# A change to a kernel

A Trainium2 kernel in Tile for eight cores. Each change is traced through the code before it is run; then its result is given, and at the end why.

## The reference

~~~python
import numpy as np
import jax
import jax.numpy as jnp
def _softmax(x, axis=-1):
    return jax.nn.softmax(x, axis=axis)
def _gelu(x):
    return jax.nn.gelu(x, approximate=True)
def _silu(x):
    return jax.nn.silu(x)
def _sigmoid(x):
    return jax.nn.sigmoid(x)
def _layernorm(x, axis=-1, eps=1e-05):
    m = jnp.mean(x, axis=axis, keepdims=True)
    v = jnp.var(x, axis=axis, keepdims=True)
    return (x - m) / jnp.sqrt(v + eps)
def _scatter_add(tgt, idx, src, axis=0):
    return tgt.at[idx].add(src)
def _segment_sum(src, seg, n):
    return jax.ops.segment_sum(src, seg, n)
kernel_name = 'mk_seq_preln_d1_jaxref_r8_18b121'
def setup_float32(seed: int=0):
    np.random.seed(seed)
    _w = jnp.asarray
    def _L0_attn_setup():
        import jax, jax.numpy as jnp
        import numpy as np
        NUM_HEADS = 16
        D_MODEL = 128
        D_K = D_MODEL // NUM_HEADS
        MAX_SEQ_LEN = 512
        ROPE_BASE = 10000.0
        BATCH = 2
        SEQ_LEN = 256
        def _rope_tables(seq_len, d_k, base=ROPE_BASE):
            theta = 1.0 / base ** (jnp.arange(0, d_k, 2, dtype=jnp.float32) / d_k)
            m = jnp.arange(seq_len, dtype=jnp.float32)
            m_theta = jnp.outer(m, theta)
            ang = jnp.concatenate([m_theta, m_theta], axis=-1)
            return (jnp.cos(ang), jnp.sin(ang))
        def _apply_rope(x, cos, sin):
            d2 = x.shape[-1] // 2
            x1, x2 = (x[..., :d2], x[..., d2:])
            x_flip = jnp.concatenate([-x2, x1], axis=-1)
            return x * cos + x_flip * sin
        key = jax.random.key(0)
        kx, kq, kk, kv, ko = jax.random.split(key, 5)
        s = 1.0 / np.sqrt(D_MODEL)
        x = jax.random.normal(kx, (BATCH, SEQ_LEN, D_MODEL), dtype=jnp.float32)
        W_Q = jax.random.uniform(kq, (D_MODEL, D_MODEL), jnp.float32, -s, s)
        W_K = jax.random.uniform(kk, (D_MODEL, D_MODEL), jnp.float32, -s, s)
        W_V = jax.random.uniform(kv, (D_MODEL, D_MODEL), jnp.float32, -s, s)
        W_O = jax.random.uniform(ko, (D_MODEL, D_MODEL), jnp.float32, -s, s)
        return {'x': x, 'W_Q': W_Q, 'W_K': W_K, 'W_V': W_V, 'W_O': W_O}
    _L0_attn_in = _L0_attn_setup()
    def _L0_ffn_setup():
        import jax, jax.numpy as jnp
        import numpy as np
        TOPK = 4
        key = jax.random.key(0)
        ks = jax.random.split(key, 9)
        B, T, D = (4, 256, 128)
        E, H = (32, 128)
        HS = H * TOPK
        s = lambda k, shape, fan: jax.random.normal(k, shape, dtype=jnp.float32) / np.sqrt(fan)
        return {'x': jax.random.normal(ks[0], (B, T, D), dtype=jnp.float32), 'router_w': s(ks[1], (E, D), D), 'router_bias': jnp.zeros((E,), dtype=jnp.float32), 'gate_w': s(ks[2], (E, H, D), D), 'up_w': s(ks[3], (E, H, D), D), 'down_w': s(ks[4], (E, D, H), H), 'sgate_w': s(ks[5], (HS, D), D), 'sup_w': s(ks[6], (HS, D), D), 'sdown_w': s(ks[7], (D, HS), HS)}
    _L0_ffn_in = _L0_ffn_setup()
    _d = {'L0_attn_x': _L0_attn_in['x'], 'L0_attn_W_Q': _L0_attn_in['W_Q'], 'L0_attn_W_K': _L0_attn_in['W_K'], 'L0_attn_W_V': _L0_attn_in['W_V'], 'L0_attn_W_O': _L0_attn_in['W_O'], 'L0_ffn_router_w': _L0_ffn_in['router_w'], 'L0_ffn_router_bias': _L0_ffn_in['router_bias'], 'L0_ffn_gate_w': _L0_ffn_in['gate_w'], 'L0_ffn_up_w': _L0_ffn_in['up_w'], 'L0_ffn_down_w': _L0_ffn_in['down_w'], 'L0_ffn_sgate_w': _L0_ffn_in['sgate_w'], 'L0_ffn_sup_w': _L0_ffn_in['sup_w'], 'L0_ffn_sdown_w': _L0_ffn_in['sdown_w']}
    _x0 = _d['L0_attn_x']
    _d['L0_attn_x'] = jax.random.normal(jax.random.fold_in(jax.random.key(0), 1), (1, 2048, 128), dtype=_x0.dtype)
    del _x0
    return _d
def reference_float32(L0_attn_x, L0_attn_W_Q, L0_attn_W_K, L0_attn_W_V, L0_attn_W_O, L0_ffn_router_w, L0_ffn_router_bias, L0_ffn_gate_w, L0_ffn_up_w, L0_ffn_down_w, L0_ffn_sgate_w, L0_ffn_sup_w, L0_ffn_sdown_w):
    def _L0_attn_ref(x, W_Q, W_K, W_V, W_O):
        import jax, jax.numpy as jnp
        import numpy as np
        NUM_HEADS = 16
        D_MODEL = 128
        D_K = D_MODEL // NUM_HEADS
        MAX_SEQ_LEN = 512
        ROPE_BASE = 10000.0
        BATCH = 2
        SEQ_LEN = 256
        def _rope_tables(seq_len, d_k, base=ROPE_BASE):
            theta = 1.0 / base ** (jnp.arange(0, d_k, 2, dtype=jnp.float32) / d_k)
            m = jnp.arange(seq_len, dtype=jnp.float32)
            m_theta = jnp.outer(m, theta)
            ang = jnp.concatenate([m_theta, m_theta], axis=-1)
            return (jnp.cos(ang), jnp.sin(ang))
        def _apply_rope(x, cos, sin):
            d2 = x.shape[-1] // 2
            x1, x2 = (x[..., :d2], x[..., d2:])
            x_flip = jnp.concatenate([-x2, x1], axis=-1)
            return x * cos + x_flip * sin
        B, S, _ = x.shape
        def proj(W):
            y = jnp.einsum('bsd,ed->bse', x, W)
            return y.reshape(B, S, NUM_HEADS, D_K).transpose(0, 2, 1, 3)
        Q, K, V = (proj(W_Q), proj(W_K), proj(W_V))
        cos, sin = _rope_tables(S, D_K)
        Q = _apply_rope(Q, cos, sin)
        K = _apply_rope(K, cos, sin)
        scores = jnp.einsum('bhsd,bhtd->bhst', Q, K) / jnp.sqrt(jnp.float32(D_K))
        causal = jnp.tril(jnp.ones((S, S), dtype=bool))
        scores = jnp.where(causal[None, None], scores, -jnp.inf)
        attn = jax.nn.softmax(scores, axis=-1)
        out = jnp.einsum('bhst,bhtd->bhsd', attn, V)
        out = out.transpose(0, 2, 1, 3).reshape(B, S, D_MODEL)
        return jnp.einsum('bsd,ed->bse', out, W_O)
    def _L0_ffn_ref(x, router_w, router_bias, gate_w, up_w, down_w, sgate_w, sup_w, sdown_w):
        import jax, jax.numpy as jnp
        import numpy as np
        TOPK = 4
        B, T, D = x.shape
        flat = x.reshape(B * T, D)
        logits = flat.astype(jnp.float32) @ router_w.T + router_bias
        scores = jax.nn.softmax(logits, axis=-1)
        topk_scores, topk_idx = jax.lax.top_k(scores, TOPK)
        topk_scores = topk_scores / jnp.clip(topk_scores.sum(axis=-1, keepdims=True), 1e-12, None)
        h = jax.nn.silu(jnp.einsum('nd,ehd->neh', flat, gate_w)) * jnp.einsum('nd,ehd->neh', flat, up_w)
        expert_out = jnp.einsum('neh,edh->ned', h, down_w)
        sel = jnp.take_along_axis(expert_out, topk_idx[:, :, None], axis=1)
        out = (sel * topk_scores.astype(flat.dtype)[:, :, None]).sum(axis=1)
        out = out + jax.nn.silu(flat @ sgate_w.T) * (flat @ sup_w.T) @ sdown_w.T
        return out.reshape(B, T, D)
    x = L0_attn_x
    x = x + _L0_attn_ref(_layernorm(x, axis=-1), L0_attn_W_Q, L0_attn_W_K, L0_attn_W_V, L0_attn_W_O)
    x = x + _L0_ffn_ref(_layernorm(x, axis=-1), L0_ffn_router_w, L0_ffn_router_bias, L0_ffn_gate_w, L0_ffn_up_w, L0_ffn_down_w, L0_ffn_sgate_w, L0_ffn_sup_w, L0_ffn_sdown_w)
    return x
_drawn_inputs = setup_float32
def setup_float32(seed=0):
    import zlib
    import numpy as np
    out = dict(_drawn_inputs(seed))
    spreads = {'L0_ffn_router_bias': (0.0, 0.1)}
    factors = {'L0_attn_W_Q': 2.961, 'L0_attn_W_K': 2.758}
    for name, (base, spread) in spreads.items():
        noise = np.random.default_rng([zlib.crc32(name.encode()), seed]).standard_normal(out[name].shape)
        drawn = base * np.exp(spread * noise) if base else spread * noise
        out[name] = jnp.asarray(drawn.astype(out[name].dtype))
    for name, factor in factors.items():
        out[name] = (out[name] * factor).astype(out[name].dtype)
    return out
def setup_inputs():
    return {k: jnp.asarray(v).astype(jnp.bfloat16) for k, v in setup_float32(0).items()}
def reference(**inputs):
    out = reference_float32(**{k: v.astype(jnp.float32) for k, v in inputs.items()})
    return jax.tree.map(lambda v: v.astype(jnp.bfloat16), out)
~~~

## The kernel

This version passes the check below. Parts that the changes do not touch are left out, as marked.

~~~python
import numpy as np
import ml_dtypes
from concourse import mybir, bass
AF = mybir.ActivationFunctionType
ALU = mybir.AluOpType
AX = mybir.AxisListType
BF = mybir.dt.bfloat16
F32 = mybir.dt.float32
I32 = mybir.dt.int32
N_CORES = 8
S = 2048
D = 128
NH = 16
DK = 8
E = 32
SCALE = float(1.0 / np.sqrt(np.float32(DK)))
EPS = 1e-5
MAGIC = float(0x5F3759DF)
NBF = ml_dtypes.bfloat16
def input_shard_spec():
    return {}
def _tables():
# ... lines 23 to 28 left out
    cosf = np.tile(cos, (NH, 1))
    sinf = np.tile(sin, (NH, 1))
# ... lines 31 to 62 left out
THR = 255.5
G_BLOCKS = [[0, 1], [2, 3, 4, 5], [6, 7, 8, 9], [10, 11, 12, 13], [14, 15]]
TILES = {"A1": (0, 128), "A2": (128, 64), "B": (192, 64)}
def kernel(tc, ins, outs):
# ... lines 67 to 80 left out
    with (
        tc.tile_pool(name="cst", bufs=1) as cst,
        tc.tile_pool(name="wrk", bufs=2) as wrk,
        tc.tile_pool(name="pp", bufs=5) as ppool,
        tc.tile_pool(name="psS", bufs=2, space=bass.MemoryType.PSUM) as psS,
        tc.tile_pool(name="psM", bufs=2, space=bass.MemoryType.PSUM) as psM,
        tc.tile_pool(name="dr", bufs=2, space=bass.MemoryType.DRAM) as drp,
        tc.tile_pool(name="psO", bufs=2, space=bass.MemoryType.PSUM) as psO,
    ):
        def ps2():
            return psS.tile([128, 2, 512], F32, name="S", tag="S")
        def ps1():
            return psM.tile([128, 512], F32, name="M", tag="M")
        def ps1b():
            return psM.tile([128, 1024], BF, name="Mb", tag="M")
        xg = []
        for gi, bl in enumerate(G_BLOCKS):
            nb = len(bl) + (2 if gi == 0 else 0)
            xg.append(cst.tile([128, nb, D], BF, name=f"x{gi}"))
        c1 = cst.tile([128, 848], BF, name="c1")
        rqm = cst.tile([128, 640], BF, name="rqm")
        wqkv = cst.tile([128, 4, D], BF, name="wqkv")
# ... lines 103 to 119 left out
        for gi, bl in enumerate(G_BLOCKS):
            if gi == 0:
                continue
            t0 = bl[0] * 128
            n = len(bl) * 128
            r = cst.tile([128, 2, n], BF, name=f"rk{gi}")
            nc.sync.dma_start(out=xg[gi][:], in_=x[t0:t0 + n, :].rearrange("(t p) d -> p t d", p=128))
# ... lines 127 to 129 left out
        for nm, (q0, T) in TILES.items():
            if nm == "A1":
                xo[nm] = xg[0][:, 0, :]
            else:
                xt_ = cst.tile([T, D], BF, name="xo" + nm)
                nc.sync.dma_start(out=xt_[:], in_=xown[:, q0:q0 + T, :].rearrange("o p d -> p (o d)"))
                xo[nm] = xt_[:]
        rwl = cst.tile([32, D], BF, name="rwl")
        nc.sync.dma_start(out=rwl[:], in_=rw)
        rbb = cst.tile([128, E], BF, name="rbb")
        nc.sync.dma_start(out=rbb[:], in_=rb.unsqueeze(0).to_broadcast([128, E]))
        gT = cst.tile([128, E, 128], BF, name="gT")
        uT = cst.tile([128, E, 128], BF, name="uT")
        dT = cst.tile([128, E, 128], BF, name="dT")
        sgT = cst.tile([128, 4, 128], BF, name="sgT")
        suT = cst.tile([128, 4, 128], BF, name="suT")
        sdT = cst.tile([128, 4, 128], BF, name="sdT")
        def dma_t(dst, src2d):
            nc.sync.dma_start_transpose(out=dst.rearrange("p e f -> p (e f)").unsqueeze(1), in_=src2d)
# ... lines 149 to 156 left out
        for gi, bl in enumerate(G_BLOCKS):
            v = cst.tile([128, len(bl), NH, 9], BF, name=f"vaug{gi}")
            nc.gpsimd.memset(v[:, :, :, 8:9], 1.0)
            vaug.append(v)
        zz = cst.tile([128, 512], BF, name="zz")
        nc.vector.memset(zz[:], 0.0)
        ones = cst.tile([128, 128], BF, name="ones")
        nc.gpsimd.memset(ones[:], 1.0)
        epst = cst.tile([128, 1], F32, name="epst")
        nc.vector.memset(epst[:], EPS)
        sel = cst.tile([32, E, 128], BF, name="sel")
        hmx = cst.tile([128, NH, 128], BF, name="hmx")
        nc.gpsimd.tensor_copy(out=hmx[:], in_=hm.unsqueeze(2).to_broadcast([128, NH, 128]))
        def newton_ops(src, n, tag, res):
            v = wrk.tile([128, n], F32, name="v" + tag)
            ib = wrk.tile([128, n], I32, name="ib" + tag)
            y0 = wrk.tile([128, n], F32, name="y0" + tag)
            ops = [lambda: nc.vector.tensor_scalar(out=v[:], in0=src, scalar1=EPS, scalar2=None, op0=ALU.add),
                   lambda: nc.vector.tensor_scalar(out=ib[:], in0=v[:].bitcast(I32), scalar1=1, scalar2=None, op0=ALU.logical_shift_right),
                   lambda: nc.vector.tensor_scalar(out=y0[:].bitcast(I32), in0=ib[:], scalar1=-1.0, scalar2=MAGIC, op0=ALU.mult, op1=ALU.add)]
            def it_ops(it, y):
                a = wrk.tile([128, n], F32, name=f"a{it}" + tag)
                b = wrk.tile([128, n], F32, name=f"b{it}" + tag)
                y2 = wrk.tile([128, n], F32, name=f"y{it + 1}" + tag)
                ops.append(lambda: nc.vector.tensor_tensor(out=a[:], in0=y[:], in1=y[:], op=ALU.mult))
                ops.append(lambda: nc.vector.scalar_tensor_tensor(out=b[:], in0=a[:], scalar=-0.5, in1=v[:], op0=ALU.mult, op1=ALU.mult))
                ops.append(lambda: nc.vector.scalar_tensor_tensor(out=y2[:], in0=b[:], scalar=1.5, in1=y[:], op0=ALU.add, op1=ALU.mult))
                return y2
            y1 = it_ops(0, y0)
            res["y" + tag] = it_ops(1, y1)
            return ops
        def zip_ops(a, b):
            for i in range(max(len(a), len(b))):
                if i < len(b):
                    b[i]()
                if i < len(a):
                    a[i]()
        def stats(mv, st, xt, idx, off):
            for k, i in enumerate(idx):
                nc.vector.bn_stats(out=st[:, off + k, :], in_=xt[:, i, :])
            for k, i in enumerate(idx):
                nc.vector.bn_aggr(out=mv[:, off + k, :], in_=st[:, off + k, :])
        xn = {gi: cst.tile([128, len(bl) + (2 if gi == 0 else 0), D], BF, name=f"xn{gi}") for gi, bl in enumerate(G_BLOCKS)}
        def lnst(xt, idx, tag):
            n = len(idx)
            st = wrk.tile([128, n, 6], F32, name="st" + tag)
            mv = wrk.tile([128, n, 2], F32, name="mv" + tag)
            stats(mv, st, xt, idx, 0)
            return mv
        def lnsd(mv, n, tag):
            sd = wrk.tile([128, n], F32, name="sd" + tag)
            nc.scalar.activation(out=sd[:], in_=mv[:, :, 1], func=AF.Sqrt, bias=epst[:])
            return sd
        def lnap(gi, idx, mv, sd, tag):
            r = wrk.tile([128, len(idx)], F32, name="r" + tag)
            nc.vector.reciprocal(out=r[:], in_=sd[:])
            for k, i in enumerate(idx):
                nc.vector.tensor_scalar(out=xn[gi][:, i, :], in0=xg[gi][:, i, :], scalar1=mv[:, k, 0:1], scalar2=r[:, k:k + 1], op0=ALU.subtract, op1=ALU.mult)
        kT = [cst.tile([128, len(bl) * 128], BF, name=f"kT{gi}") for gi, bl in enumerate(G_BLOCKS)]
        qm = {nm: cst.tile([128, NH, T], BF, name="qm" + nm) for nm, (q0, T) in TILES.items()}
        wT = cst.tile([128, 6, D], BF, name="wT")
        warm = cst.tile([128, 1], F32, name="warm")
        def transp(gi, idx, xT, eng):
            pt = ps1b()
            for k, i in enumerate(idx):
                nc.tensor.transpose(pt[:, k * 128:(k + 1) * 128], xn[gi][:, i, :], ident)
            if eng == "act":
                nc.scalar.copy(out=xT[:], in_=pt[:, 0:len(idx) * 128])
            else:
                nc.vector.tensor_copy(out=xT[:], in_=pt[:, 0:len(idx) * 128])
        def proj_rope(lw, a, rhs, tab, n, tag):
            pk = ps1()
            nc.tensor.matmul(pk[:, 0:n], lhsT=wT[:, lw + a, :], rhs=rhs, start=True, stop=True)
            t = wrk.tile([128, n], BF, name=f"t{a}" + tag)
            nc.vector.tensor_tensor(out=t[:], in0=tab[:, a, :], in1=pk[:, 0:n], op=ALU.mult)
            return t
        def proj_v(gi, xk, eng):
            nb = len(G_BLOCKS[gi])
            pv = ps1()
            for i in range(nb):
                nc.tensor.matmul(pv[:, i * 128:(i + 1) * 128], lhsT=xk[:, i * 128:(i + 1) * 128], rhs=wT[:, 4, :], start=True, stop=True)
            dst = vaug[gi][:, :, :, 0:8].rearrange("p b h d -> p (b h) d")
            srcv = pv[:, 0:nb * 128].rearrange("p (bh d) -> p bh d", d=8)
            if eng == "act":
                nc.scalar.copy(out=dst, in_=srcv)
            else:
                nc.vector.tensor_copy(out=dst, in_=srcv)
        mvr = cst.tile([128, 10, 2], F32, name="mvr")
        str_ = cst.tile([128, 10, 6], F32, name="str")
        goff = {2: 0, 3: 4, 4: 8}
        yr = {}
        def stat_ops(gi):
            ops = []
            n = len(G_BLOCKS[gi])
            for i in range(n):
                ops.append(lambda i=i: nc.vector.bn_stats(out=str_[:, goff[gi] + i, :], in_=xg[gi][:, i, :]))
            for i in range(n):
                ops.append(lambda i=i: nc.vector.bn_aggr(out=mvr[:, goff[gi] + i, :], in_=str_[:, goff[gi] + i, :]))
            return ops
        def rest_ln():
            for f in stat_ops(2):
                f()
            yield 1
            zip_ops(newton_ops(mvr[:, 0:4, 1], 4, "a", yr), stat_ops(3) + stat_ops(4))
            ready.add(2)
            yield 8
            zip_ops(newton_ops(mvr[:, 4:10, 1], 6, "b", yr), [])
            ready.add(3)
            ready.add(4)
            yield 1
        ready = set()
        def xn_rest(gi):
            for i in range(len(G_BLOCKS[gi])):
                k = goff[gi] + i
                nc.vector.tensor_scalar(out=xn[gi][:, i, :], in0=xg[gi][:, i, :], scalar1=mvr[:, k, 0:1], scalar2=(yr["ya"][:, k:k + 1] if gi == 2 else yr["yb"][:, k - 4:k - 3]), op0=ALU.subtract, op1=ALU.mult)
        done_groups = set()
        def group(gi):
            nb = len(G_BLOCKS[gi])
            kn = nb * 128
            tag = f"g{kn}"
            xT = wrk.tile([128, kn], BF, name="xT" + tag)
            if gi > 1:
                while gi not in ready:
                    yield 1
                xn_rest(gi)
                yield 2
            transp(gi, range(nb), xT, "dve")
            yield 1
            t0 = proj_rope(0, 0, xT[:], rk[gi], kn, tag)
            yield 1
            t1 = proj_rope(0, 1, xT[:], rk[gi], kn, tag)
            (nc.vector if gi == 1 else nc.gpsimd).tensor_tensor(out=kT[gi][:], in0=t0[:], in1=t1[:], op=ALU.add)
            yield 1
            proj_v(gi, xT[:], "dve")
            done_groups.add(gi)
        def blk(j):
            for gi, bl in enumerate(G_BLOCKS):
                if j in bl:
                    return gi, bl.index(j)
        def o_alloc():
            o = psO.tile([128, 512], F32, name="O", tag="O")
            nc.tensor.matmul(o[:], lhsT=zz[:, 0:128], rhs=zz[:], start=True, stop=True, skip_group_check=True)
            return o
        ob_of = {}
        def items_of(nm, js):
            q0, T = TILES[nm]
            return [(j, max(0, 16 * j - q0), 16 * j >= q0) for j in js]
# ... lines 304 to 326 left out
        def emit_E(s):
            ps, tot = s
            pt = ppool.tile([128, 2, 512], BF, name="P", tag="P")
            nc.scalar.activation(out=pt[:, :, 0:tot], in_=ps[:, :, 0:tot], func=AF.Exp, scale=SCALE)
            return pt
# ... lines 332 to 349 left out
        ob = {nm: cst.tile([T, D], BF, name="ob" + nm) for nm, (q0, T) in TILES.items()}
        fpay = cst.tile([1, 32], BF, name="fpay")
        fall = cst.tile([1, N_CORES, 32], BF, name="fall")
        st_ = {}
        def chain(nm, wt, af, ab):
            q0, T = TILES[nm]
            o, obase = ob_of[nm]
            oT = wrk.tile([128, 4 * T], BF, name="oT" + nm)
            nc.vector.tensor_copy(out=oT[:], in_=o[:, obase:obase + 4 * T])
            yield wt[0]
            pt = ab()
            for g in range(4):
                nc.tensor.transpose(pt[0:T, g * 128:(g + 1) * 128], oT[:, g * T:(g + 1) * T], ident)
            pv = pt[0:T, 0:512].rearrange("p (h r) -> p h r", r=32)
            rs = wrk.tile([T, NH], F32, name="rs" + nm)
            nc.vector.reciprocal(out=rs[:], in_=pv[:, :, 8])
            at = wrk.tile([T, NH, DK], BF, name="at" + nm)
            nc.vector.tensor_tensor(out=at[:], in0=pv[:, :, 0:8], in1=rs[:].unsqueeze(2).to_broadcast([T, NH, DK]), op=ALU.mult)
            good = wrk.tile([T, NH], F32, name="good" + nm)
            nc.gpsimd.tensor_scalar(out=good[:], in0=rs[:], scalar1=1e-25, scalar2=None, op0=ALU.is_ge)
            good2 = wrk.tile([T, NH], F32, name="goodb" + nm)
            nc.gpsimd.tensor_scalar(out=good2[:], in0=rs[:], scalar1=1e20, scalar2=None, op0=ALU.is_le)
            okq = cst.tile([T, NH], BF, name="okq" + nm)
            nc.gpsimd.tensor_tensor(out=okq[:], in0=good[:], in1=good2[:], op=ALU.mult)
            okt[nm] = okq
            yield from chain_rest(nm, at, wt, af, ab)
        okt = {}
        def chain_rest(nm, at, wt, af, ab):
# ... lines 378 to 381 left out
            aT = wrk.tile([128, T], BF, name="aT" + nm)
# ... lines 383 to 386 left out
            x1 = wrk.tile([T, D], F32, name="x1" + nm)
            nc.vector.tensor_tensor(out=x1[:], in0=xo[nm], in1=py[0:T, 0:128], op=ALU.add)
            st1 = wrk.tile([T, 6], F32, name="st1" + nm)
            nc.vector.bn_stats(out=st1[:], in_=x1[:])
            mv = wrk.tile([T, 2], F32, name="mv1" + nm)
            nc.vector.bn_aggr(out=mv[:], in_=st1[:])
            v = wrk.tile([T, 1], F32, name="vc" + nm)
            nc.vector.tensor_scalar(out=v[:], in0=mv[:, 1:2], scalar1=EPS, scalar2=None, op0=ALU.add)
            ib = wrk.tile([T, 1], I32, name="ic" + nm)
            nc.vector.tensor_scalar(out=ib[:], in0=v[:].bitcast(I32), scalar1=1, scalar2=None, op0=ALU.logical_shift_right)
            y = wrk.tile([T, 1], F32, name="yc" + nm)
            nc.vector.tensor_scalar(out=y[:].bitcast(I32), in0=ib[:], scalar1=-1.0, scalar2=MAGIC, op0=ALU.mult, op1=ALU.add)
            for it, c in ((0, -3.0), (1, -12.0)):
                a = wrk.tile([T, 1], F32, name=f"ac{it}" + nm)
                nc.vector.scalar_tensor_tensor(out=a[:], in0=y[:], scalar=v[:], in1=y[:], op0=ALU.mult, op1=ALU.mult)
                z = wrk.tile([T, 1], F32, name=f"zc{it}" + nm)
                nc.vector.scalar_tensor_tensor(out=z[:], in0=a[:], scalar=c, in1=y[:], op0=ALU.add, op1=ALU.mult)
                y = z
            xnc = wrk.tile([T, D], BF, name="xnc" + nm)
# ... lines 406 to 409 left out
            x2T = wrk.tile([128, T], BF, name="x2T" + nm)
            nc.vector.tensor_scalar(out=x2T[:], in0=pt3[:, 0:T], scalar1=0.0625, scalar2=None, op0=ALU.mult)
            st_[nm] = [x1, x2T, None]
            yield wt[4]
            pl = af()
            nc.tensor.matmul(pl[0:T, 0:E], lhsT=x2T[:], rhs=rwT[:], start=True, stop=True)
            lg = wrk.tile([T, E], F32, name="lg" + nm)
            nc.vector.tensor_tensor(out=lg[:], in0=rbb[0:T, :], in1=pl[0:T, 0:E], op=ALU.add)
            nmx = wrk.tile([T, 1], F32, name="nm" + nm)
            mx = wrk.tile([T, 8], F32, name="mx" + nm)
            nc.vector.max(out=mx[:], in_=lg[:])
            pe = wrk.tile([T, E], F32, name="pe" + nm)
            zs = wrk.tile([T, 1], F32, name="zs" + nm)
            if nm == "B":
                nc.vector.tensor_scalar(out=nmx[:], in0=mx[:, 0:1], scalar1=-0.5, scalar2=None, op0=ALU.mult)
                th = wrk.tile([T, E], F32, name="th" + nm)
                yield wt[5]
                nc.scalar.activation(out=th[:], in_=lg[:], func=AF.Tanh, bias=nmx[:], scale=0.5)
                den = wrk.tile([T, E], F32, name="den" + nm)
                nc.vector.tensor_scalar(out=den[:], in0=th[:], scalar1=-1.0, scalar2=1.0, op0=ALU.mult, op1=ALU.add)
                nc.vector.reciprocal(out=den[:], in_=den[:])
                nc.vector.scalar_tensor_tensor(out=pe[:], in0=th[:], scalar=1.0, in1=den[:], op0=ALU.add, op1=ALU.mult, accum_out=zs[:])
            else:
                nc.vector.tensor_scalar(out=nmx[:], in0=mx[:, 0:1], scalar1=-1.0, scalar2=None, op0=ALU.mult)
                yield wt[5]
                nc.scalar.activation(out=pe[:], in_=lg[:], func=AF.Exp, bias=nmx[:], accum_out=zs[:])
            pmk = wrk.tile([T, E], F32, name="pmk" + nm)
            s4 = wrk.tile([T, 1], F32, name="s4" + nm)
            nc.vector.scalar_tensor_tensor(out=pmk[:], in0=lg[:], scalar=mx[:, 3:4], in1=pe[:], op0=ALU.is_ge, op1=ALU.mult, accum_out=s4[:])
            dn = wrk.tile([T, 1], F32, name="dn" + nm)
            nc.vector.tensor_scalar(out=dn[:], in0=zs[:], scalar1=1e-12, scalar2=s4[:], op0=ALU.mult, op1=ALU.max)
            rd = wrk.tile([T, 1], F32, name="rd" + nm)
            nc.vector.reciprocal(out=rd[:], in_=dn[:])
            wg = wrk.tile([T, E], BF, name="wg" + nm)
            nc.vector.tensor_scalar(out=wg[:], in0=pmk[:], scalar1=rd[:], scalar2=None, op0=ALU.mult)
            yield wt[6]
            pw = ab()
            nc.tensor.transpose(pw[0:32, 0:T], wg[:], ident[0:T, 0:T])
            wgT = wrk.tile([32, T], BF, name="wgT" + nm)
            nc.vector.tensor_copy(out=wgT[:], in_=pw[0:32, 0:T])
            st_[nm][2] = wgT
            if nm == "B":
                return
            wd = drp.tile([E, T], BF, name="wd" + nm)
            nc.sync.dma_start(out=wd[:], in_=wgT[:])
            xw = cst.tile([128, E, T], BF, name="xw" + nm)
            wb = cst.tile([128, E, T], BF, name="wb" + nm, tag="wb" + nm)
            for hf in range(2):
                es = slice(hf * 16, hf * 16 + 16)
                nc.sync.dma_start(out=wb[:, es, :].rearrange("p e n -> p (e n)"), in_=wd[es, :].rearrange("e n -> (e n)").unsqueeze(0).to_broadcast([128, 16 * T]))
            yield 6
            for q in range(4):
                es = slice(q * 8, q * 8 + 8)
                eng = nc.gpsimd if q == 3 else nc.vector
                eng.tensor_tensor(out=xw[:, es, :], in0=x2T[:].unsqueeze(1).to_broadcast([128, 8, T]), in1=wb[:, es, :], op=ALU.mult)
            xwd[nm] = xw
        xwd = {}
        LST = [("s", e) for e in range(4)] + [("r", e) for e in range(E)]
        def wof(it):
            kind, e = it
            return (gT[:, e, :], uT[:, e, :], dT[:, e, :]) if kind == "r" else (sgT[:, e, :], suT[:, e, :], sdT[:, e, :])
        yac = {}
        def down(hh, sub):
            off = 0
            for nm, k in sub:
                T = TILES[nm][1]
                nc.tensor.matmul(yac[nm], lhsT=hh[:, off:off + T], rhs=wof(LST[k])[2], start=(k == 0), stop=(k == 35), skip_group_check=True)
                off += T
                if k == 35:
                    nc.vector.tensor_tensor(out=ob[nm][0:T, :], in0=st_[nm][0][:], in1=yac[nm], op=ALU.add)
        def pack(ents, width):
            res, cur, w = [], [], 0
            for nm, k in ents:
                T = TILES[nm][1]
                if w + T > width:
                    res.append(cur)
                    cur, w = [], 0
                cur.append((nm, k))
                w += T
            if cur:
                res.append(cur)
            return res
        sgof = {}
        def gate(pair, name):
            pg = ps2().rearrange("p a b -> p (a b)")
            off = 0
            sg = wrk.tile([128, 1024], BF, name="sgp", bufs=6)
            for nm, k in pair:
                T = TILES[nm][1]
                nc.tensor.matmul(pg[:, off:off + T], lhsT=wof(LST[k])[0], rhs=st_[nm][1][:], start=True, stop=True)
                sgof[(nm, k)] = (sg, off)
                off += T
            nc.scalar.activation(out=sg[:, 0:off], in_=pg[:, 0:off], func=AF.Silu)
        def up(ch, mode):
            pu = ps1()
            off = 0
            for nm, k in ch:
                T = TILES[nm][1]
                kind, e = LST[k]
                ur = xwd[nm][:, e, :] if kind == "r" else st_[nm][1][:]
                nc.tensor.matmul(pu[:, off:off + T], lhsT=wof(LST[k])[1], rhs=ur, start=True, stop=True)
                off += T
            sg, so = sgof[ch[0]]
            hh = wrk.tile([128, 512], BF, name="hh", bufs=6)
            if mode == "pool":
                uu = wrk.tile([128, 512], BF, name="uu", bufs=3)
                nc.scalar.copy(out=uu[:, 0:off], in_=pu[:, 0:off])
                nc.gpsimd.tensor_tensor(out=hh[:, 0:off], in0=sg[:, so:so + off], in1=uu[:, 0:off], op=ALU.mult)
            else:
                nc.vector.tensor_tensor(out=hh[:, 0:off], in0=sg[:, so:so + off], in1=pu[:, 0:off], op=ALU.mult)
            return hh, ch
        def weight_b(e0, n):
            T = 64
            x1, x2T, wgT = st_["B"]
            if "B" not in xwd:
                xwd["B"] = cst.tile([128, E, T], BF, name="xwB")
            pb = psO.tile([128, 512], F32, name="O", tag="O")
            for k in range(n):
                nc.tensor.matmul(pb[:, k * T:(k + 1) * T], lhsT=sel[:, e0 + k, :], rhs=wgT[:], start=True, stop=True)
            wb = wrk.tile([128, 512], BF, name="wbB", bufs=3)
            nc.scalar.copy(out=wb[:, 0:n * T], in_=pb[:, 0:n * T])
            nc.vector.tensor_tensor(out=xwd["B"][:, e0:e0 + n, :], in0=x2T[:].unsqueeze(1).to_broadcast([128, n, T]), in1=wb[:, 0:n * T].rearrange("p (e n) -> p e n", n=T), op=ALU.mult)
        every = {}
        ov = outs[0][:][0].rearrange("(i c) d -> i c d", c=N_CORES)
        def send(nms):
            shared = []
            for nm in nms:
                q0, T = TILES[nm]
                every[nm] = cst.tile([T, N_CORES, D], BF, name="ev" + nm)
                shared.append(every[nm][:])
            with tc.collective(replica_groups=[list(range(N_CORES))], shared_outs=shared, sems=len(nms)) as cc:
                for i, nm in enumerate(nms):
                    cc.remote_dma_broadcast_einops(every[nm][:], ob[nm][:], remote_sem=cc.sems[i], repeat="R p f -> S p R f")
                for i, nm in enumerate(nms):
                    cc.wait_inc(cc.sems[i], 16, acquire=[every[nm][:]])
            for nm in nms:
                q0, T = TILES[nm]
                nc.sync.dma_start(out=ov[q0:q0 + T], in_=every[nm][:])
        def local_flag():
            pf = ps1()
            for i, nm in enumerate(("A1", "A2", "B")):
                T = TILES[nm][1]
                nc.tensor.matmul(pf[:, 0:NH], lhsT=ones[0:T, :], rhs=okt[nm][:], start=(i == 0), stop=(i == 2))
            nc.vector.tensor_scalar(out=fpay[:, 0:NH], in0=pf[0:1, 0:NH], scalar1=THR, scalar2=None, op0=ALU.is_ge)
            nc.vector.tensor_scalar(out=fpay[:, NH:32], in0=pf[0:1, 0:NH], scalar1=THR, scalar2=None, op0=ALU.is_ge)
            with tc.collective(replica_groups=[list(range(N_CORES))], shared_outs=[fall[:]], sems=1) as cc:
                cc.remote_dma_broadcast_einops(fall[:], fpay[:], remote_sem=cc.sems[0], repeat="R p f -> S p R f")
                cc.wait_inc(cc.sems[0], 16, acquire=[fall[:]])
        def exact_attention(nm, mcol, pos):
            q0, T = TILES[nm]
            p0 = q0 % 128
            kidx = wrk.tile([T, S], F32, name="xs", bufs=1)
            nc.sync.dma_start(out=kidx[:], in_=kidx_d.to_broadcast([T, S]))
            mask = cst.tile([T, S], F32, name="xmask", tag="wbA1")
            nc.vector.tensor_scalar(out=mask[:], in0=kidx[:], scalar1=pos[0:T, mcol:mcol + 1], scalar2=-1e30, op0=ALU.is_gt, op1=ALU.mult)
            at = wrk.tile([T, NH, DK], BF, name="at" + nm)
            for h in range(NH):
                sm = wrk.tile([T, S], F32, name="xs", bufs=1)
                for half in range(2):
                    ps = ps2().rearrange("p a b -> p (a b)")
                    for jj in range(8):
                        gi, bi = blk(8 * half + jj)
                        nc.tensor.matmul(ps[0:T, jj * 128:(jj + 1) * 128], lhsT=qm[nm][:, h, :], rhs=kT[gi][:, bi * 128:(bi + 1) * 128], start=True, stop=True)
                    nc.vector.tensor_tensor(out=sm[:, half * 1024:(half + 1) * 1024], in0=mask[:, half * 1024:(half + 1) * 1024], in1=ps[0:T, :], op=ALU.add)
                nb = wrk.tile([T, 1], F32, name="xnb")
                nc.vector.tensor_reduce(out=nb[:], in_=sm[:], axis=AX.X, op=ALU.max)
                nb2 = wrk.tile([T, 1], F32, name="xnb2")
                nc.vector.tensor_scalar(out=nb2[:], in0=nb[:], scalar1=-SCALE, scalar2=None, op0=ALU.mult)
                pe = wrk.tile([T, S], BF, name="xp", bufs=1)
                zs = wrk.tile([T, 1], F32, name="xz")
                nc.scalar.activation(out=pe[:], in_=sm[:], func=AF.Exp, scale=SCALE, bias=nb2[:], accum_out=zs[:])
                rz = wrk.tile([T, 1], F32, name="xrz")
                nc.vector.reciprocal(out=rz[:], in_=zs[:])
                pT = wrk.tile([128, 16, T], BF, name="xpT", bufs=1)
                for r in range(4):
                    pt = ps1b()
                    for jj in range(4):
                        nc.tensor.transpose(pt[:, jj * T:(jj + 1) * T], pe[:, (4 * r + jj) * 128:(4 * r + jj + 1) * 128], ident[0:T, 0:T])
                    nc.vector.tensor_copy(out=pT[:, 4 * r:4 * r + 4, :], in_=pt[:, 0:4 * T].rearrange("p (a n) -> p a n", n=T))
                po = psO.tile([128, 512], F32, name="O", tag="O")
                for j in range(16):
                    gi, bi = blk(j)
                    nc.tensor.matmul(po[0:T, 0:DK], lhsT=pT[:, j, :], rhs=vaug[gi][:, bi, h, 0:8], start=(j == 0), stop=(j == 15))
                nc.vector.tensor_scalar(out=at[:, h, :], in0=po[0:T, 0:DK], scalar1=rz[:], scalar2=None, op0=ALU.mult)
            return at
        def fallback():
            pos = wrk.tile([128, 3], F32, name="xpos", bufs=1)
            pr = pos_d[bass.ds(pid, 1)].rearrange("o p t -> p (o t)")
            nc.sync.dma_start(out=pos[:, 0:2], in_=pr)
            nc.sync.dma_start(out=pos[0:64, 2:3], in_=pr[64:128, 1:2])
            for nm, mcol in (("A1", 0), ("A2", 1), ("B", 2)):
                T = TILES[nm][1]
                at = exact_attention(nm, mcol, pos)
                for _ in chain_rest(nm, at, (1,) * 7, ps1, ps1b):
                    pass
            yb = psO.tile([128, 512], F32, name="O", tag="O")
            yac["A1"] = yb[0:128, 0:128]
            yac["A2"] = yb[0:64, 128:256]
            yac["B"] = yb[0:64, 256:384]
            xwd.pop("B")
            for e0 in range(0, E, 8):
                weight_b(e0, 8)
            for nm in ("A1", "A2", "B"):
                for pr_ in pack([(nm, k) for k in range(36)], 1024):
                    gate(pr_, "x")
                    for ch in pack(pr_, 512):
                        down(*up(ch, "dve"))
            send(["A1", "A2", "B"])
        rwT = cst.tile([128, E], BF, name="rwT")
        def warm_pe(o, n, w=512):
            for _ in range(n):
                nc.tensor.matmul(o[:, 0:w], lhsT=zz[:, 0:128], rhs=zz[:, 0:w], start=False, stop=False, skip_group_check=True)
        EN = mybir.EngineType
        with tc.manual_schedule(engines={EN.PE, EN.Activation, EN.DVE}):
            o1 = o_alloc()
            o2 = o_alloc()
            ob_of["A1"] = (o1, 0)
            ob_of["A2"] = (o2, 0)
            ob_of["B"] = (o2, 256)
            warm_pe(o2, 5)
            mvk = lnst(xg[0], [2, 3], "k")
            sdk = lnsd(mvk, 2, "k")
            p = ps2()
            for i in range(2):
                nc.tensor.matmul(p[:, i, 0:256], lhsT=wqkv[:, i, :], rhs=pm, start=True, stop=True)
            lnap(0, [2, 3], mvk, sdk, "k")
            nc.scalar.copy(out=wT[:, 0:2, :].rearrange("p b d -> p (b d)"), in_=p[:, 0, 0:256])
            warm_pe(o2, 1)
            xTk = wrk.tile([128, 256], BF, name="xTk")
# ... lines 639 to 644 left out
            lnap(0, [0, 1], mvq, sdq, "q")
            nc.scalar.copy(out=wT[:, 2:4, :].rearrange("p b d -> p (b d)"), in_=p[:, 1, 0:256])
            pvo = ps2()
            for i in range(2):
                nc.tensor.matmul(pvo[:, i, 0:128], lhsT=wqkv[:, 2 + i, :], rhs=ident, start=True, stop=True)
            nc.scalar.copy(out=wT[:, 4:6, :], in_=pvo[:, :, 0:128])
            xTq = wrk.tile([128, 256], BF, name="xTq")
            warm_pe(o2, 3)
# ... lines 653 to 663 left out
            qT = wrk.tile([128, 256], BF, name="qT")
            nc.vector.tensor_tensor(out=qT[:], in0=tq0[:], in1=tq1[:], op=ALU.add)
            def q_heads(nm, h0, h1):
                q0, T = TILES[nm]
                nc.vector.tensor_tensor(out=qm[nm][:, h0:h1, :], in0=qT[:, q0:q0 + T].unsqueeze(1).to_broadcast([128, h1 - h0, T]), in1=hmx[:, h0:h1, 0:T], op=ALU.mult)
            q_heads("A1", 0, 8)
            q_heads("A1", 8, 16)
            us = []
            def U(nm, js):
                us.append((nm, js, 0))
                us.append((nm, js, 1))
            for nm, js in (("A1", [0]), ("A1", [1]), ("A2", [0, 1]), ("B", [0, 1]),
                           ("A1", [2]), ("A1", [3, 5]), ("A2", [2, 3]), ("A2", [4, 5]),
                           ("A1", [4, 6, 7]), ("A2", [6, 7]), ("A2", [8, 9]), ("B", [2, 3]), ("A2", [10, 11]),
                           ("B", [4, 5]), ("B", [6, 7]), ("B", [8, 9]), ("B", [10, 11]), ("B", [12, 13]), ("B", [14, 15])):
                U(nm, js)
            N = len(us)
            last = {}
            for i, u in enumerate(us):
                last[u[0]] = i
            S_ = {0: emit_S(us[0]), 1: emit_S(us[1])}
            lnap(1, [0, 1, 2, 3], mv1, sd1, "1")
            q_heads("A2", 0, 16)
            run_order = group(1)
            next(run_order)
            q_heads("B", 0, 16)
            def rwprep():
                p = ps1()
                nc.tensor.matmul(p[:, 0:E], lhsT=rwl[:], rhs=c1[0:32, 0:32], start=True, stop=True)
                nc.vector.tensor_copy(out=rwT[:], in_=p[:, 0:E])
                nc.gpsimd.tensor_copy(out=sel[:], in_=pm[0:32, 0:32].unsqueeze(2).to_broadcast([32, E, 128]))
                yield 1
            fill = []
            def run_fill():
                for f in list(fill):
                    if f[1] > 0:
                        f[1] -= 1
                    if f[1] == 0:
                        try:
                            f[1] = next(f[0])
                        except StopIteration:
                            fill.remove(f)
            def start(g):
                fill.append([g, 0])
            at = {0: [run_order], 1: [rest_ln()], 5: [group(2)], 14: [group(3), rwprep()], 20: [group(4)]}
            W = (1, 1, 1, 3, 1, 2, 2)
            for u in range(N):
                for g in at.get(u, []):
                    start(g)
                pt = emit_E(S_.pop(u))
                run_fill()
                if u + 2 < N:
                    for j in us[u + 2][1]:
                        while blk(j)[0] not in done_groups:
                            assert fill
                            run_fill()
                    S_[u + 2] = emit_S(us[u + 2])
                emit_PV(us[u], pt)
                for nm in ("A1", "A2"):
                    if last[nm] == u:
                        start(chain(nm, W, ps1, ps1b))
        with tc.manual_schedule(engines={EN.PE, EN.Activation}):
            ybank = psO.tile([128, 512], F32, name="O", tag="O")
            yac["A1"] = ybank[0:128, 0:128]
            yac["A2"] = ybank[0:64, 128:256]
            yac["B"] = ybank[0:64, 256:384]
            def bf():
                return psO.tile([128, 512], F32, name="O", tag="O")
            def bb():
                return psO.tile([128, 1024], BF, name="Ob", tag="O")
            cb = chain("B", (1, 2, 1, 5, 1, 1, 3), bf, bb)
            start(cb)
            run_fill()
            ents = [("A1", k) for k in range(36)] + [("A2", k) for k in range(36)]
            pairs = pack(ents, 1024)
            entb = [("B", k) for k in range(36)]
            pb_ = pack(entb, 1024)
            lag = []
            def push(h):
                lag.append(h)
                if len(lag) > 2:
                    down(*lag.pop(0))
            gate(pairs[0], "a")
            ci = 0
            nb = 0
            for i, pr in enumerate(pairs):
                if i + 1 < len(pairs):
                    gate(pairs[i + 1], "a")
                elif "B" in st_:
                    gate(pb_[0], "b")
                    nb = 1
                for ch in pack(pr, 512):
                    run_fill()
                    push(up(ch, "pool" if ci % 3 == 1 else "dve"))
                    ci += 1
            while fill:
                run_fill()
            weight_b(0, 4)
            local_flag()
            while nb < len(pb_):
                gate(pb_[nb], "b")
                nb += 1
            chs = pack(entb, 512)
            weight_b(4, 8)
            for i, ch in enumerate(chs):
                e = 12 + 8 * i
                if e < E:
                    weight_b(e, min(8, E - e))
                push(up(ch, "dve"))
            while lag:
                down(*lag.pop(0))
        send(["A1", "A2", "B"])
        fl = wrk.tile([128, 1], I32, name="flag")
        nc.vector.tensor_reduce(out=fl[0:1, :], in_=fall[:].rearrange("p r o -> p (r o)"), axis=AX.X, op=ALU.min)
        ok = nc.values_load(fl[0:1, 0:1], min_val=0, max_val=1)
        with tc.If(ok == 0):
            fallback()
~~~

## The check

Each version is built for the chip and then run in the instruction-level simulator with its race detector on. The run must end, and the outputs must be finite and agree with the reference within bounds. A version can fail by a data race, a semaphore race, a deadlock, NaN or inf, wrong values, a read of memory that it has not written, or a refusal by the build. The simulator fills memory that was never written with NaN and refuses most reads of bytes that still belong to an earlier tile. Tile gives a tile its slot at its first write; tiles of one tag take their slots in the order in which the code first writes them, while other ready work may be reordered; a deadlock over slots is found when the kernel is built.

## Change 1, to the kernel above

~~~diff
--- before.py
+++ after.py
@@ -165,7 +165,7 @@
         epst = cst.tile([128, 1], F32, name="epst")
         nc.vector.memset(epst[:], EPS)
         sel = cst.tile([32, E, 128], BF, name="sel")
-        hmx = cst.tile([128, NH, 128], BF, name="hmx")
+        hmx = cst.tile([128, NH, 128], BF, name="hmx", tag="hmx")
         nc.gpsimd.tensor_copy(out=hmx[:], in_=hm.unsqueeze(2).to_broadcast([128, NH, 128]))
         def newton_ops(src, n, tag, res):
             v = wrk.tile([128, n], F32, name="v" + tag)
@@ -500,17 +500,17 @@
                 sgof[(nm, k)] = (sg, off)
                 off += T
             nc.scalar.activation(out=sg[:, 0:off], in_=pg[:, 0:off], func=AF.Silu)
-        def up(ch, mode):
+        def up(ch, mode, raw=False):
             pu = ps1()
             off = 0
             for nm, k in ch:
                 T = TILES[nm][1]
                 kind, e = LST[k]
-                ur = xwd[nm][:, e, :] if kind == "r" else st_[nm][1][:]
+                ur = xwd[nm][:, e, :] if kind == "r" and not raw else st_[nm][1][:]
                 nc.tensor.matmul(pu[:, off:off + T], lhsT=wof(LST[k])[1], rhs=ur, start=True, stop=True)
                 off += T
             sg, so = sgof[ch[0]]
-            hh = wrk.tile([128, 512], BF, name="hh", bufs=6)
+            hh = cst.tile([128, 512], BF, name=f"tB{ch[0][1]}") if raw else wrk.tile([128, 512], BF, name="hh", bufs=6)
             if mode == "pool":
                 uu = wrk.tile([128, 512], BF, name="uu", bufs=3)
                 nc.scalar.copy(out=uu[:, 0:off], in_=pu[:, 0:off])
@@ -575,7 +575,7 @@
                 nc.vector.tensor_reduce(out=nb[:], in_=sm[:], axis=AX.X, op=ALU.max)
                 nb2 = wrk.tile([T, 1], F32, name="xnb2")
                 nc.vector.tensor_scalar(out=nb2[:], in0=nb[:], scalar1=-SCALE, scalar2=None, op0=ALU.mult)
-                pe = wrk.tile([T, S], BF, name="xp", bufs=1)
+                pe = cst.tile([T, S], BF, name="xp", tag="hmx")
                 zs = wrk.tile([T, 1], F32, name="xz")
                 nc.scalar.activation(out=pe[:], in_=sm[:], func=AF.Exp, scale=SCALE, bias=nb2[:], accum_out=zs[:])
                 rz = wrk.tile([T, 1], F32, name="xrz")
@@ -606,7 +606,6 @@
             yac["A1"] = yb[0:128, 0:128]
             yac["A2"] = yb[0:64, 128:256]
             yac["B"] = yb[0:64, 256:384]
-            xwd.pop("B")
             for e0 in range(0, E, 8):
                 weight_b(e0, 8)
             for nm in ("A1", "A2", "B"):
@@ -706,7 +705,7 @@
             def start(g):
                 fill.append([g, 0])
             at = {0: [run_order], 1: [rest_ln()], 5: [group(2)], 14: [group(3), rwprep()], 20: [group(4)]}
-            W = (1, 1, 1, 3, 1, 2, 2)
+            W = (2, 2, 1, 4, 1, 2, 2)
             for u in range(N):
                 for g in at.get(u, []):
                     start(g)
@@ -743,33 +742,68 @@
                 lag.append(h)
                 if len(lag) > 2:
                     down(*lag.pop(0))
-            gate(pairs[0], "a")
+            prs = {nm: pack([(nm, k) for k in range(36)], 1024) for nm in ("A1", "A2", "B")}
+            prs["B"] = [[("B", k) for k in range(0, 4)] + [("B", k) for k in range(4, 12)], [("B", k) for k in range(12, 28)], [("B", k) for k in range(28, 36)]]
+            work = [("A1", p_) for p_ in prs["A1"]]
+            rest = [("A2", p_) for p_ in prs["A2"]]
+            tB = {}
             ci = 0
-            nb = 0
-            for i, pr in enumerate(pairs):
-                if i + 1 < len(pairs):
-                    gate(pairs[i + 1], "a")
-                elif "B" in st_:
-                    gate(pb_[0], "b")
-                    nb = 1
-                for ch in pack(pr, 512):
+            added = False
+            def next_pair():
+                nonlocal added
+                if not added and "B" in st_:
+                    work[:0] = [("B", p_) for p_ in prs["B"]]
+                    added = True
+                if not work and rest:
+                    work.extend(rest)
+                    rest.clear()
+                return work.pop(0) if work else None
+            cur = next_pair()
+            gate(cur[1], "a")
+            while cur:
+                nx = next_pair()
+                if nx:
+                    gate(nx[1], "a")
+                if cur[0] == "B":
+                    p_ = cur[1]
+                    chs = [p_[0:4], p_[4:12]] if p_[0][1] == 0 else pack(p_, 512)
+                else:
+                    chs = pack(cur[1], 512)
+                for ch in chs:
                     run_fill()
-                    push(up(ch, "pool" if ci % 3 == 1 else "dve"))
+                    mode = "pool" if ci % 3 == 1 else "dve"
                     ci += 1
+                    if cur[0] == "B":
+                        hh, _ = up(ch, mode, raw=True)
+                        if ch[0][1] == 0:
+                            push((hh, ch))
+                        else:
+                            tB[ch[0][1]] = (hh, ch)
+                    else:
+                        push(up(ch, mode))
+                cur = nx
+                if cur is None:
+                    cur = next_pair()
+                    if cur:
+                        gate(cur[1], "a")
             while fill:
                 run_fill()
-            weight_b(0, 4)
+            wgT = st_["B"][2]
+            for half in range(2):
+                pb = ps2()
+                for k in range(16):
+                    nc.tensor.matmul(pb[:, k // 8, (k % 8) * 64:(k % 8 + 1) * 64], lhsT=sel[:, 16 * half + k, :], rhs=wgT[:], start=True, stop=True)
+                for q in range(2):
+                    t_, ch = tB[4 + 16 * half + 8 * q]
+                    hh = wrk.tile([128, 512], BF, name="hh", bufs=6)
+                    if q == 1:
+                        wb = wrk.tile([128, 512], BF, name="wbB", bufs=3)
+                        nc.scalar.copy(out=wb[:], in_=pb[:, q, :])
+                        nc.vector.tensor_tensor(out=hh[:], in0=t_[:], in1=wb[:], op=ALU.mult)
+                    else:
+                        nc.vector.tensor_tensor(out=hh[:], in0=t_[:], in1=pb[:, q, :], op=ALU.mult)
+                    push((hh, ch))
             local_flag()
-            while nb < len(pb_):
-                gate(pb_[nb], "b")
-                nb += 1
-            chs = pack(entb, 512)
-            weight_b(4, 8)
-            for i, ch in enumerate(chs):
-                e = 12 + 8 * i
-                if e < E:
-                    weight_b(e, min(8, E - e))
-                push(up(ch, "dve"))
             while lag:
                 down(*lag.pop(0))
         send(["A1", "A2", "B"])
~~~

### Trace

1. Hunks in order.
 - `hmx` gets `tag="hmx"` (cst, 4096 B per partition).
 - `up` gains `raw`: routed items then multiply unscaled `st_[nm][1]`, and the product goes to a cst tile `tB{k}`.
 - The fallback's `pe` moves from wrk `xp` to cst tag `hmx`.
 - `xwd.pop("B")` goes.
 - `W` becomes `(2, 2, 1, 4, 1, 2, 2)`.
 - The expert loop is rewritten: A1, A2 and B are packed separately, B is put at the front of `work` once `"B" in st_`, and B's routing weights are applied afterwards from `pb = ps2()`. `local_flag` follows that, and the main-path `weight_b` calls go.

2. Tag `hmx`. `hmx` is 16*128*2 = 4096 B; `xp` is [T, 2048] bf16 = 4096 B. Could `xp` overwrite masks still needed? The readers of `hmx` are the `q_heads` calls, all in the first schedule, far before `fallback()`. The 48 `xp` tiles follow one another, each dying at its transposes before the next head's `activation`. Closed by that order.

3. Space. The raw chunks start at k = 0, 4, 12, 20, 28: five tiles of 1024 B, so +5120 B; wrk `xp` gives back 4096 B; `xwB` still exists through the fallback. Net growth is 1 KiB, and the total cannot be formed from the printed lines.

4. `xwd.pop("B")`. Its key was made by main-path `weight_b`, which no longer runs there. In the fallback, `if "B" not in xwd` now creates the tile once. A retained pop would have found no key, so the removal matches.

5. `W` and first reads of A1/A2 data. The last A1 unit is u = 17, so its first run is at u = 18. The yields before `xwd` sum to 14, plus `yield 6` = 20, so the 21st run sets `xwd["A1"]`. Runs u = 18..37 are 20, and the `run_fill()` after `start(cb)` is the 21st; extra calls in the waiting loop only bring it forward. A1's first routed `up` comes later. A2 ends at u = 25: 12 runs in the first schedule, one at `start(cb)`, then the eighth chunk sets `xwd["A2"]`. A1 has 9 chunks, so A2's first `up` is chunk 10. Both are in time, on the reading that the left-out part of `chain_rest` yields each of `wt[1]` to `wt[3]` once.

6. B's deferred weighting. For half = 1, q = 1, `tB[4 + 16 + 8]` = `tB[28]` holds experts 24..31; `sel[:, 16 + k]` for k = 8..15 fills `pb[:, 1, :]` with experts 24..31, 64 columns each. For half = 0, q = 0: `tB[4]`, experts 0..7. Indices and [128, 512] shapes agree. Scaling after `up` is algebraically the same, since the weight is per token. The q = 0 multiply has one PSUM input on VectorE, which is legal; q = 1 goes through a ScalarE copy. The pool mode reads only SBUF on GpSimd.

7. Gate widths. B's first pair has 12 items, 768 columns, and its second chunk reads `sg[:, 256:768]` through `sgof[ch[0]]`. Each 64-column output stays inside a 512-column bank. `sgp` has six buffers, and only about two are awaiting `up`. No fault there.

8. The accumulators. `yac["A1"]`, `yac["A2"]` and `yac["B"]` are columns 0:128, 128:256 and 256:384 of one tile `ybank`, [128, 512] F32 = 2048 B, exactly one bank. `down` issues `start=(k == 0)` for each name. The Trainium skill's PSUM page says a first matmul clears the written-bits of the whole bank over the quadrants it writes, and a later non-first matmul overwrites where the bit is clear. A2 and B both write partitions 0:64, quadrants 0 and 1. Are these groups still opened one after another?

9. Before the change, the push order was A1 0..35, A2 0..35, B 0..35, so each start followed the previous group's end. Now run the new loop. `start(cb)` and its `run_fill` consume the first part of chain B, which yields `wt[0]` = 1. With `wt[1..3]` = 2, 1, 5 (yields in left-out lines), `st_["B"]` appears at the ninth chunk's `run_fill`. A1 pairs hold 8, 8, 8, 8, 4 items, giving chunks 2+2+2+2+1.
 - cur = A1 pair 0: next is pair 1; chunks 1 and 2.
 - cur = A1 pair 3: next is pair 4; chunks 7 and 8.
 - cur = A1 pair 4: 8 runs done, B absent, `work` empty, so `rest` is loaded and next = A2 pair 0; chunk 9 sets `st_["B"]`.
 - cur = A2 pair 0: next inserts B at the front and returns B pair 0; A2 k = 0..15 are pushed.
 - cur = B pair 0: chunk k = 0..3 is pushed, chunk 4..11 is kept in `tB`.
 - B's remaining pairs run, then A2 pairs 1 and 2 push k = 16..35.

10. Does `lag` reorder this? It pops from the front, so the downs stay A2 0..15, B 0..3, A2 16..35, B 4..35. TensorE matmuls start and complete in program order, per the skill's TensorE page. The B k = 0 matmul therefore clears the bits of columns 128:256 in quadrants 0 and 1. A2 k = 16 has `start=False`, finds them clear and overwrites. The sum of A2's k = 0..15 (four shared slices and experts 0..11) is lost. B itself survives, since no start follows.

11. Does this depend on the unseen yields? If `st_["B"]` comes one chunk earlier, B 0..3 precedes A2's k = 0, whose start clears B's bits; B's first deferred down then overwrites B's shared part. Earlier still, B's start falls inside A1's group and costs tokens 0..63. Only readiness after the thirteenth chunk, when A2's last pair looks for a successor, would escape, against a printed yield sum of nine. `skip_group_check=True` silences the group check, and nothing waits or faults.

12. `local_flag` uses its own `ps1` bank, with `okt["B"]` set early in chain B and `while fill` drained before it. The final `send` follows the lag drain.

13. Ranking: the interleaved accumulation groups in `ybank` are certain under the traced order, finite, and large for A2 (16 of 36 contributions dropped). No race or missing write was found ahead of it. The forecast is finite but wrong output values.

Verdict before the run: it gives wrong values (chance of passing: 9 in 100).

### Result

The version gave wrong values.

~~~text
AssertionError: relative error 2.594038e-01 > 2e-2
assert 0.25940379021469295 < 0.02
~~~

## Trying a fix

Steps 8 to 10 found this fault: `start=(k == 0)` for B clears A2's written-bits in `ybank` mid-sum. The error 0.2594 against 2e-2 is this loss of A2's k = 0..15. The bank needs one opening for all three groups, before any `down`, whatever order `work` takes.

~~~diff
--- before.py
+++ after.py
@@ -474,5 +474,5 @@
             for nm, k in sub:
                 T = TILES[nm][1]
-                nc.tensor.matmul(yac[nm], lhsT=hh[:, off:off + T], rhs=wof(LST[k])[2], start=(k == 0), stop=(k == 35), skip_group_check=True)
+                nc.tensor.matmul(yac[nm], lhsT=hh[:, off:off + T], rhs=wof(LST[k])[2], start=False, stop=(k == 35), skip_group_check=True)
                 off += T
                 if k == 35:
@@ -603,5 +603,5 @@
                 for _ in chain_rest(nm, at, (1,) * 7, ps1, ps1b):
                     pass
-            yb = psO.tile([128, 512], F32, name="O", tag="O")
+            yb = o_alloc()
             yac["A1"] = yb[0:128, 0:128]
             yac["A2"] = yb[0:64, 128:256]
@@ -723,5 +723,5 @@
                         start(chain(nm, W, ps1, ps1b))
         with tc.manual_schedule(engines={EN.PE, EN.Activation}):
-            ybank = psO.tile([128, 512], F32, name="O", tag="O")
+            ybank = o_alloc()
             yac["A1"] = ybank[0:128, 0:128]
             yac["A2"] = ybank[0:64, 128:256]
~~~

`o_alloc` writes zeros over all 128 partitions and 512 columns and sets every bit, so each `down` adds and none clears. The fallback's `yb` is opened likewise. The new risk is slots: `ybank` takes one of the two `O` buffers before chain B's tiles, which must then share the other. Each of the printed ones is evacuated before the next is written; the left-out ones likely are too. No byte is added. A second value fault in the deferred weighting remains possible but was not found. Chance of passing: 88 in 100.

The patched version passed the check.

The pass confirms that opening each bank once removes the wrong values; the patched version was not run on a chip. The patch cures the fault and keeps the change's loop. It gives up one `O` buffer from before chain B's tiles. "this loss of A2's k = 0..15" guesses at left-out yields; neither run singles out those terms. No run tests the fallback's `yb` hunk alone.

## Why change 1 failed

By the Trainium skill's PSUM page, a first matmul clears the written-bits of the whole bank over the quadrants it writes, and a later non-first matmul overwrites where the bit is clear. Before the change, order protected `down`: all of A1, then A2, then B. The page measured this loss on trn2 with no error raised, so a chip would likely be wrong too (not run).

The trace in hindsight. Step 10 decided it, on steps 8 and 9.

In step 11, "Only readiness after the thirteenth chunk" would escape is false. A2's pairs hold 16, 16 and 4 items, chunks 10–11, 12–13 and 14. Pair 1 asks for its successor after chunk 11, so readiness at chunk 12, 13 or 14 already puts B after all of A2; later than 14, `tB` is never filled. Its "Earlier still" holds only from chunk 6 back: with readiness at chunk 7, A1's last pair is already chosen, and B follows it as with chunk 8.

Steps 5 and 9 rest on unprinted yields in `chain_rest`; the runs support some interleaving but do not single out A2's 16 terms. Steps 2 and 4 concern the fallback, and nothing printed says whether it ran; the runs show only that its lines got through the build. The trace named no second fault, and the patched version showed none.

To carry over. When a change reorders or interleaves accumulation groups that share a PSUM bank and partition quadrants, list the new order of first matmuls: each one issued with `start=True` clears the written-bits of every other open group there, even on disjoint columns.
